# A change to a kernel

A Trainium2 kernel in Tile for eight cores. Each change is traced through the code before it is run; then its result is given, and at the end why.

## The inputs

From the reference program:

~~~python
kernel_name = 'mk_xattn_seq_d1_seqx_r4_71632c'
~~~

The reference program's inputs, by name, type and shape, before any split over the cores:

~~~text
x: bfloat16 [8, 512, 256]
ctx_1024: bfloat16 [8, 512, 256]
L0_xattn_Wq: bfloat16 [256, 256]
L0_xattn_bq: bfloat16 [256]
L0_xattn_Wk: bfloat16 [256, 256]
L0_xattn_bk: bfloat16 [256]
L0_xattn_Wv: bfloat16 [256, 256]
L0_xattn_bv: bfloat16 [256]
L0_xattn_Wo: bfloat16 [256, 256]
L0_xattn_bo: bfloat16 [256]
L0_xattn_ln1_g: bfloat16 [256]
L0_xattn_ln1_b: bfloat16 [256]
L0_xattn_W1: bfloat16 [256, 1024]
L0_xattn_b1: bfloat16 [1024]
L0_xattn_W2: bfloat16 [1024, 256]
L0_xattn_b2: bfloat16 [256]
L0_xattn_ln2_g: bfloat16 [256]
L0_xattn_ln2_b: bfloat16 [256]
~~~

## The kernel

This version passes the check below.

~~~python
import contextlib
import concourse.bass as bass
import concourse.tile as tile
from concourse import mybir
from concourse.masks import make_identity
from concourse.replica_groups import get_cc_xor_peer_info
F32 = mybir.dt.float32
BF16 = mybir.dt.bfloat16
I32 = mybir.dt.int32
ACT = mybir.ActivationFunctionType
ALU = mybir.AluOpType
ET = mybir.EngineType
S, D, H, DK, FF = 512, 256, 16, 16, 1024
QT = 4
GROUP = [list(range(8))]
N_ARMS = 128
def input_shard_spec():
    b8 = (("core_a", "core_b", "hbm"), None, None)
    return {"x": b8, "ctx_1024": b8}
def kernel(tc, ins, outs):
    nc = tc.nc
    out = outs[0]
    W = {k[len("L0_xattn_"):]: v for k, v in ins.items() if k.startswith("L0_")}
    x, ctx = ins["x"], ins["ctx_1024"]
    with (
        tc.sbuf_pool(name="const", bufs=1) as cp,
        tc.sbuf_pool(name="probs", bufs=8) as pp,
        tc.sbuf_pool(name="work", bufs=2) as wp,
        tc.psum_pool(name="ps_s", bufs=2) as ps_s,
        tc.psum_pool(name="ps_pv", bufs=1) as ps_pv,
        tc.psum_pool(name="ps_m", bufs=3) as ps_m,
    ):
        rows_fed = [0]
        def mm(out_, lhsT, rhs, **kw):
            rows_fed[0] += rhs.free_size() * lhsT.shape[0] // 128
            return nc.tensor.matmul(out_, lhsT, rhs, **kw)
        def tp(out_, in_, idn):
            rows_fed[0] += in_.shape[0]
            return nc.tensor.transpose(out_, in_, idn)
        def const(shape, dt, name):
            return cp.tile(shape, dt, name=name)
        stack = contextlib.ExitStack()
        stack.enter_context(tc.manual_schedule(engines={ET.PE, ET.Activation, ET.Pool, ET.DVE}))
        wq = const([128, 2, D], BF16, "wq")
        wk = const([128, 2, D], BF16, "wk")
        wv = const([128, 2, D], BF16, "wv")
        wo = const([128, 2, D], BF16, "wo")
        w1 = const([128, 2, FF], BF16, "w1")
        w2 = const([128, 8, D], BF16, "w2")
        cT = const([128, 2, S], BF16, "cT")
        xT = const([128, 2, S], BF16, "xT")
        cols_r = const([16, 128], BF16, "cols_r")
        brow = const([128, D], BF16, "brow")
        bvb = const([128, D], BF16, "bvb")
        gb2 = const([128, 2 * D], BF16, "gb2")
        warm = const([128, 512], BF16, "warm")
        nc.vector.memset(warm[:], 0.0)
        nc.vector.memset(brow[:], 0.0)
        ident = const([128, 128], BF16, "ident")
        orow = const([128, 256], BF16, "orow")
        nc.vector.memset(orow[:], 0.0)
        nc.vector.memset(orow[0:1, :], 1.0)
        def kp(w):
            return w[:, :].rearrange("(k p) n -> p k n", p=128)
        def load_all(eng, dst, n):
            eng.dma_start(out=dst, in_=W[n][:].partition_broadcast(128))
        x_sb = const([128, QT - 1, D], BF16, "x_sb")
        bob = const([128, D], BF16, "bob")
        g1b = const([128, D], BF16, "g1b")
        b1b = const([128, D], BF16, "b1b")
        cols_at = {}
        def load_cols_r(eng, n, k):
            at = cols_at[n] = sum(w for _, w in cols_at.values()), k
            eng.dma_start(out=cols_r[at[0]:at[0] + k, :], in_=W[n][:].rearrange("(k p) -> k p", p=128))
        nc.sync.dma_start_transpose(out=cT[:, :, 0:128], in_=ctx[0, 0:128, :])
        nc.scalar.dma_start(out=x_sb[:, 0, :], in_=x[0, 0:128, :])
        nc.scalar.dma_start(out=wk[:], in_=kp(W["Wk"]))
        nc.gpsimd.dma_start(out=wq[:], in_=kp(W["Wq"]))
        make_identity(nc, ident[:])
        pidx = const([128, 1], I32, "pidx")
        nc.gpsimd.iota(pidx[:], pattern=[[0, 1]], base=0, channel_multiplier=1)
        nc.gpsimd.dma_start(out=brow[0:1, :], in_=W["bq"][:].rearrange("(o n) -> o n", o=1))
        nc.gpsimd.dma_start(out=wv[:], in_=kp(W["Wv"]))
        load_all(nc.gpsimd, bvb[:], "bv")
        for src, dst in ((ctx, cT), (x, xT)):
            nc.sync.dma_start_transpose(out=dst[:, :, 128:], in_=src[0, 128:, :])
        for n, k in (("b1", 8), ("b2", 2), ("bo", 2), ("ln1_g", 2), ("ln1_b", 2)):
            load_cols_r(nc.sync, n, k)
        nc.sync.dma_start(out=x_sb[:, 1:, :], in_=x[0, 128:384, :].rearrange("(t p) d -> p t d", p=128))
        load_all(nc.gpsimd, bob[:], "bo")
        nc.sync.dma_start(out=wo[:], in_=kp(W["Wo"]))
        nc.sync.dma_start(out=w1[:], in_=kp(W["W1"]))
        nc.sync.dma_start(out=w2[:], in_=kp(W["W2"]))
        load_all(nc.sync, g1b[:], "ln1_g")
        load_all(nc.sync, b1b[:], "ln1_b")
        load_all(nc.sync, gb2[:, 0:D], "ln2_g")
        load_all(nc.sync, gb2[:, D:], "ln2_b")
        warm_o = const([1, 1], F32, "warm_o")
        nc.scalar.activation(warm_o[:], orow[0:1, 0:1], ACT.Exp)
        nc.vector.tensor_single_scalar(pidx[:], pidx[:], 16, op=ALU.bitwise_and)
        m_odd = const([128, 1], F32, "m_odd")
        m_even = const([128, 1], F32, "m_even")
        nc.vector.tensor_scalar(m_odd[:], pidx[:], 0.0, None, op0=ALU.is_gt)
        nc.vector.tensor_scalar(m_even[:], pidx[:], 0.0, None, op0=ALU.is_equal)
        first = const([128, 128], BF16, "first")
        nc.vector.memset(first[:], 0.0)
        nc.vector.memset(first[0:1, 0:1], 1.0)
        lrow = const([128, H, DK + 1], BF16, "lrow")
        nc.vector.memset(lrow[:], 0.0)
        nc.vector.memset(lrow[:, :, DK:DK + 1], 1.0)
        v_aug = const([128, QT, H, DK + 1], BF16, "v_aug")
        nc.vector.memset(v_aug[:, :, :, DK:DK + 1], 1.0)
        neghalf = const([128, 1], F32, "neghalf")
        nc.vector.memset(neghalf[:], -0.5)
        eps = const([128, 1], F32, "eps")
        nc.vector.memset(eps[:], 1e-5)
        xb = const([128, QT - 1, D], BF16, "xb")
        xbT = const([128, 2, 128], BF16, "xbT")
        kM = const([128, 2, 2, 256], BF16, "kM")
        kT = const([128, 2, S], BF16, "kT")
        qT = const([128, 2, S], BF16, "qT")
        qbd = const([128, 2, 8, 256], BF16, "qbd")
        nc.gpsimd.memset(qbd[:].rearrange("p t h q -> p (t h q)").bitcast(F32), 0.0)
        cols = const([128, 16], F32, "cols")
        b1f = const([128, 8], BF16, "b1f")
        nb1 = const([128, 8], F32, "nb1")
        cc_b = const([128, 2], BF16, "cc_b")
        cbc = const([128, D], BF16, "cbc")
        bcb = const([128, D], BF16, "bcb")
        b2_c, bo_c, g1_c, b1_c = (cols[:, 8 + 2 * i:10 + 2 * i] for i in range(4))
        o_sb = const([128, QT, D], BF16, "o_sb")
        gath = const([128, QT, 7, D], BF16, "gath")
        def layer_norm_stats(y, on_act):
            st = wp.tile([128, 6], F32, tag="st", name="st")
            nc.vector.bn_stats(st[:], y)
            mv = wp.tile([128, 2], F32, tag="mv", name="mv")
            nc.vector.bn_aggr(mv[:], st[:])
            ve = wp.tile([128, 1], F32, tag="ve", name="ve")
            rs = wp.tile([128, 1], F32, tag="rs", name="rs")
            if on_act:
                nc.scalar.activation(rs[:], mv[:, 1:2], ACT.Abs_reciprocal_sqrt, bias=eps[:])
            else:
                nc.gpsimd.tensor_scalar(ve[:], mv[:, 1:2], 1e-5, None, op0=ALU.add)
                nc.gpsimd.tensor_tensor(rs[:], ve[:], neghalf[:], op=ALU.pow)
            return mv[:, 0:1], rs[:]
        halves = [
            (qt, kb, half)
            for qt in range(QT)
            for kb in [qt, *range(qt)]
            for half in range(2)
        ]
        sc_t, p_t, pv_t, masks = {}, {}, {}, {}
        def scores(i):
            qt, kb, half = halves[i]
            qs = slice(qt * 128, (qt + 1) * 128)
            sc = ps_s.tile([128, 2, 4, 128], F32, tag="s", name="sc")
            ks = slice(kb * 128, (kb + 1) * 128)
            if qt < 2:
                for te in range(4):
                    for j in range(2):
                        g = half * 2 + j
                        r = slice(32 * g, 32 * g + 32)
                        mm(sc[:, j, te, :], kM[r, te % 2, te // 2, ks], qT[r, te // 2, qs], start=True, stop=True)
            else:
                for j in range(2):
                    mm(sc[:, j], kT[:, half, ks],
                       qbd[:, half, j * 4:j * 4 + 4, (qt - 2) * 128:(qt - 1) * 128], start=True, stop=True)
            sc_t[i] = sc
        def probs(i):
            qt, kb, half = halves[i]
            p = pp.tile([128, 2, 4, 128], BF16, tag="p", name="p")
            nc.scalar.activation(p[:], sc_t.pop(i)[:], ACT.Exp, scale=0.25)
            p_t[i] = p
        def mask(i):
            qt, kb, half = halves[i]
            if kb == qt:
                pf = p_t[i][:].rearrange("p a b q -> p (a b) q")
                masks[i] = nc.gpsimd.affine_select(
                    out=pf, in_=pf, compare_op=ALU.is_gt, fill=0.0, base=0,
                    pattern=[[0, 8], [1, 128]], channel_multiplier=-1,
                )
        ready = sorted(range(len(halves)), key=lambda i: (halves[i][0], i + (3 if halves[i][0] == halves[i][1] else 1), i))
        ready_at = {i: i + (3 if halves[i][0] == halves[i][1] else 1) for i in ready}
        def values(i):
            qt, kb, half = halves[i]
            if qt not in pv_t:
                pv_t[qt] = ps_pv.tile([128, H, DK + 1], F32, tag="pv", name="pv")
                mm(pv_t[qt][:], (first if qt == 0 else warm[:, 0:128])[:], lrow[:], start=True, stop=False)
            pv, p = pv_t[qt], p_t.pop(i)
            last = i == [r for r in ready if halves[r][0] == qt][-1]
            for j in range(2):
                for te in range(4):
                    h = (te // 2) * 8 + 2 * (half * 2 + j) + te % 2 if qt < 2 else half * 8 + j * 4 + te
                    mm(
                        pv[:, h, :], p[:, j, te, :], v_aug[:, kb, h, :],
                        start=False, stop=last and j == 1 and te == 3,
                    )
            return last
        def tail(qt):
            last_qt = qt == QT - 1
            qs = slice(qt * 128, (qt + 1) * 128)
            pv = pv_t.pop(qt)
            if last_qt:
                nc.scalar.activation(warm_o[:], orow[0:1, 0:1], ACT.Abs_reciprocal_sqrt)
            rec = wp.tile([128, H, 1], F32, tag="rec", name="rec")
            nc.vector.reciprocal(rec[:], pv[:, :, DK:DK + 1])
            cx = wp.tile([128, H, DK], BF16, tag="cx", name="cx")
            nc.vector.tensor_tensor(cx[:], pv[:, :, 0:DK], rec[:].to_broadcast([128, H, DK]), op=ALU.mult)
            yield
            pt = ps_m.tile([128, 2, 128], BF16, tag="m", name="ptc")
            cxf = cx[:].rearrange("p h d -> p (h d)")
            for k in range(2):
                tp(pt[:, k, :], cxf[:, k * 128:(k + 1) * 128], ident[:])
            cxT = wp.tile([128, 2, 128], BF16, tag="cxT", name="cxT")
            if last_qt:
                nc.vector.tensor_copy(cxT[:, 0, :], pt[:, 0, :])
                nc.scalar.copy(cxT[:, 1, :], pt[:, 1, :])
            else:
                nc.vector.tensor_copy(cxT[:], pt[:])
            yield
            y = ps_m.tile([128, D], F32, tag="m", name="y")
            if last_qt:
                for k in range(2):
                    mm(y[:, k * 128:(k + 1) * 128], xbT[:, k, :], ident[:], start=k == 0, stop=False)
            for k in range(2):
                mm(y[:], cxT[:, k, :], wo[:, k, :], start=not last_qt and k == 0, stop=k == 1)
            if last_qt:
                y_sb = y
            else:
                y_sb = wp.tile([128, D], BF16, tag="y_sb", name="y_sb")
                nc.vector.tensor_tensor(y_sb[:], y[:], xb[:, qt, :], op=ALU.add)
            mu, rs = layer_norm_stats(y_sb[:], last_qt)
            yield
            yield
            xh = wp.tile([128, D], BF16, tag="xh", name="xh")
            nc.vector.tensor_scalar(xh[:], y_sb[:], mu, rs, op0=ALU.subtract, op1=ALU.mult)
            yield
            pt2 = ps_m.tile([128, 2, 128], BF16, tag="m", name="pt2")
            for k in range(2):
                tp(pt2[:, k, :], xh[:, k * 128:(k + 1) * 128], ident[:])
            x1T = wp.tile([128, 2, 128], BF16, tag="x1T", name="x1T")
            for k in range(2):
                if last_qt and k:
                    nc.scalar.activation(x1T[:, k, :], pt2[:, k, :], ACT.Identity, scale=g1_c[:, k:k + 1], bias=b1_c[:, k:k + 1])
                else:
                    nc.vector.tensor_scalar(x1T[:, k, :], pt2[:, k, :], g1_c[:, k:k + 1], b1_c[:, k:k + 1], op0=ALU.mult, op1=ALU.add)
            yield
            if not last_qt:
                x1c = wp.tile([128, D], BF16, tag="x1c", name="x1c")
                nc.gpsimd.tensor_tensor(x1c[:], xh[:], g1b[:], op=ALU.mult)
                nc.gpsimd.tensor_tensor(x1c[:], x1c[:], bcb[:], op=ALU.add)
            hT = wp.tile([128, 8, 128], BF16, tag="hT", name="hT")
            for half in range(2):
                ph = ps_m.tile([128, 4, 128], F32, tag="m", name="ph")
                for f4 in range(4):
                    f = half * 4 + f4
                    for k in range(2):
                        mm(ph[:, f4, :], w1[:, k, f * 128:(f + 1) * 128], x1T[:, k, :], start=k == 0, stop=k == 1)
                nc.vector.tensor_tensor(
                    hT[:, half * 4:half * 4 + 4, :], ph[:],
                    nb1[:, half * 4:half * 4 + 4].unsqueeze(2).to_broadcast([128, 4, 128]), op=ALU.max,
                )
                yield
                yield
            z = ps_m.tile([128, D], F32, tag="m", name="z")
            if last_qt:
                mm(z[:], ident[:], cbc[:], start=True, stop=False)
                for k in range(2):
                    mm(z[:, k * 128:(k + 1) * 128], x1T[:, k, :], ident[:], start=False, stop=False)
            for f in range(8):
                mm(z[:], hT[:, f, :], w2[:, f, :], start=not last_qt and f == 0, stop=f == 7)
                if f == 3:
                    yield
                    yield
            t1 = wp.tile([128, D], BF16, tag="t1", name="t1")
            if last_qt:
                mu2, rs2 = layer_norm_stats(z[:], True)
                nc.vector.scalar_tensor_tensor(t1[:], z[:], mu2, gb2[:, 0:D], op0=ALU.subtract, op1=ALU.mult)
                nc.vector.scalar_tensor_tensor(o_sb[:, qt, :], t1[:], rs2, gb2[:, D:], op0=ALU.mult, op1=ALU.add)
                return
            z_sb = wp.tile([128, D], BF16, tag="z_sb", name="z_sb")
            nc.vector.tensor_tensor(z_sb[:], z[:], x1c[:], op=ALU.add)
            mu2, rs2 = layer_norm_stats(z_sb[:], False)
            nc.vector.scalar_tensor_tensor(t1[:], z_sb[:], mu2, gb2[:, 0:D], op0=ALU.subtract, op1=ALU.mult)
            yield
            yield
            nc.vector.scalar_tensor_tensor(o_sb[:, qt, :], t1[:], rs2, gb2[:, D:], op0=ALU.mult, op1=ALU.add)
        def send(cc, slot, q0, q1):
            n = q1 - q0
            for arm in tc.SwitchCoreId([ET.Pool, ET.SP], n=N_ARMS):
                rank = arm.logical % 8
                if rank:
                    to = get_cc_xor_peer_info(arm.logical, rank, node_id_4=arm.node_id_4)
                    for q in range(q0, q1):
                        cc.remote_dma(
                            gath[:, q, rank - 1, :], o_sb[:, q, :], remote_sem=cc.sems[slot],
                            pid=to.peer_pid, routing_id=to.peer_routing_id, dma_engine_mask=to.peer_dma_mask,
                        )
                else:
                    cc.wait_entry_barrier(synchronizes=[])
                    inc = sum(
                        get_cc_xor_peer_info(arm.logical + r, r, node_id_4=arm.node_id_4).peer_dma_mask.bit_count()
                        for r in range(1, 8)
                    )
                    for q in range(q0, q1):
                        nc.sync.dma_start(out=out[0, q * 128:(q + 1) * 128, :], in_=o_sb[:, q, :])
                    cc.wait_inc(cc.sems[slot], inc * n, acquire=[gath[:, q0:q1, :, :]])
                    for q in range(q0, q1):
                        nc.sync.dma_start(
                            out=out[1:8, q * 128:(q + 1) * 128, :].rearrange("r p d -> p r d"), in_=gath[:, q, :, :])
        with stack:
            def dummy(n):
                wps = ps_m.tile([128, 512], F32, tag="m", name="wps")
                for _ in range(n):
                    mm(wps[:], warm[:, 0:128], warm[:], start=True, stop=True)
            def fill(n):
                if n > 0:
                    wps = ps_m.tile([128, 512], F32, tag="m", name="wps")
                    while n > 0:
                        w_ = min(512, -(-n // 64) * 64)
                        mm(wps[:, 0:w_], warm[:, 0:128], warm[:, 0:w_], start=True, stop=True)
                        n -= w_
            def q_proj(ks):
                n = ks.stop - ks.start
                pq = ps_m.tile([128, 2, n], F32, tag="m", name="pq")
                for t in range(2):
                    for k in range(2):
                        mm(pq[:, t, :], wq[:, k, t * 128:(t + 1) * 128], xT[:, k, ks], start=k == 0, stop=False)
                    mm(pq[:, t, :], brow[:, t * 128:(t + 1) * 128], orow[:, 0:n], start=False, stop=True)
                nc.vector.tensor_copy(qT[:, :, ks], pq[:])
            def k_proj(ks):
                pk = ps_m.tile([128, 2, ks.stop - ks.start], F32, tag="m", name="pk")
                for t in range(2):
                    for k in range(2):
                        mm(pk[:, t, :], wk[:, k, t * 128:(t + 1) * 128], cT[:, k, ks], start=k == 0, stop=k == 1)
                return pk
            def kq0():
                ks = slice(0, 128)
                px = ps_m.tile([128, 2, 128], BF16, tag="m", name="px")
                for k in range(2):
                    tp(px[:, k, :], x_sb[:, 0, k * 128:(k + 1) * 128], ident[:])
                nc.vector.tensor_copy(xT[:, :, ks], px[:])
                pk = k_proj(ks)
                nc.vector.tensor_scalar(kM[:, 0, :, ks], pk[:], m_even[:], None, op0=ALU.mult)
                nc.scalar.mul(kM[:, 1, :, ks], pk[:], m_odd[:])
                q_proj(ks)
                nc.vector.tensor_copy(kT[:, :, ks], pk[:])
            def kq1():
                ks = slice(128, 256)
                pk = k_proj(ks)
                nc.vector.tensor_copy(kT[:, :, ks], pk[:])
                nc.vector.tensor_scalar(kM[:, 0, :, ks], kT[:, :, ks], m_even[:], None, op0=ALU.mult)
                nc.vector.tensor_scalar(kM[:, 1, :, ks], kT[:, :, ks], m_odd[:], None, op0=ALU.mult)
                q_proj(ks)
            def q23():
                q_proj(slice(256, 512))
                for h in range(8):
                    r = slice(16 * h, 16 * h + 16)
                    nc.sync.dma_start(out=qbd[r, :, h, :], in_=qT[r, :, 256:])
            def k23():
                ks = slice(256, 512)
                nc.vector.tensor_copy(kT[:, :, ks], k_proj(ks)[:])
            def v_proj(kb):
                pv = ps_m.tile([128, D], F32, tag="m", name="pvp")
                for k in range(2):
                    mm(pv[:], cT[:, k, kb * 128:(kb + 1) * 128], wv[:, k, :], start=k == 0, stop=k == 1)
                nc.vector.tensor_tensor(
                    v_aug[:, kb, :, 0:DK], pv[:].rearrange("p (h d) -> p h d", h=H),
                    bvb[:].rearrange("p (h d) -> p h d", h=H), op=ALU.add)
            def load_cols():
                pc = ps_m.tile([128, 16], BF16, tag="m", name="pc")
                tp(pc[:], cols_r[:], ident[0:16, 0:16])
                nc.vector.tensor_copy(cols[:], pc[:])
                nc.vector.tensor_copy(b1f[:], pc[:, 0:8])
                nc.vector.tensor_scalar(nb1[:], pc[:, 0:8], -1.0, None, op0=ALU.mult)
                for k in range(2):
                    nc.vector.tensor_scalar(xbT[:, k, :], xT[:, k, 384:], bo_c[:, k:k + 1], None, op0=ALU.add)
                nc.gpsimd.tensor_tensor(xb[:], x_sb[:], bob[:].unsqueeze(1).to_broadcast([128, QT - 1, D]), op=ALU.add)
            def fold_b1():
                pc2 = ps_m.tile([128, 2], F32, tag="m", name="pc2")
                for k in range(2):
                    for f in range(8):
                        mm(pc2[:, k:k + 1], w2[:, f, k * 128:(k + 1) * 128], b1f[:, f:f + 1], start=f == 0, stop=f == 7)
                nc.vector.tensor_tensor(cc_b[:], pc2[:], b2_c, op=ALU.add)
            def fold_row():
                pr = ps_m.tile([128, D], F32, tag="m", name="pr")
                for k in range(2):
                    mm(pr[:, k * 128:(k + 1) * 128], cc_b[:, k:k + 1].to_broadcast([128, 128]), ident[:], start=True, stop=True)
                nc.vector.tensor_copy(cbc[:], pr[:])
                nc.gpsimd.tensor_tensor(bcb[:], cbc[:], b1b[:], op=ALU.add)
            dummy(6)
            kq0()
            dummy(1)
            scores(0)
            kq1()
            scores(1)
            extra = {
                0: q23, 1: lambda: (v_proj(0), fill(256)), 2: lambda: (k23(), load_cols()), 3: lambda: (v_proj(1), fill(256)),
                4: lambda: (fill(256), fold_b1()), 5: lambda: fill(512), 6: fold_row, 7: lambda: v_proj(2), 12: lambda: v_proj(3),
            }
            tails = []
            pending = list(ready)
            opens_at = {0: 0}
            def step():
                for t in tails[:]:
                    if next(t, "end") == "end":
                        tails.remove(t)
            def slot(i):
                if i < len(halves):
                    probs(i)
                if i:
                    mask(i - 1)
                if 0 < i < len(halves) - 1:
                    scores(i + 1)
                step()
                if i in extra:
                    extra[i]()
                n = 0
                while pending and max(ready_at[pending[0]], opens_at.get(halves[pending[0]][0], 99)) <= i and (n < 2 or i == len(halves)):
                    q = pending.pop(0)
                    n += 1
                    if values(q):
                        tails.append(tail(halves[q][0]))
                        opens_at[halves[q][0] + 1] = i + 2
                step()
            for i in range(14):
                slot(i)
        tc.hold_ready_signals(GROUP, behind=masks[12].ins)
        with tc.collective(replica_groups=GROUP, shared_outs=[gath[:]], sems=2) as cc:
            with tc.manual_schedule(engines={ET.PE, ET.Activation, ET.Pool, ET.DVE}):
                for i in range(14, len(halves) + 1):
                    slot(i)
                while len(tails) > 1:
                    step()
            send(cc, 0, 0, 3)
            with tc.manual_schedule(engines={ET.PE, ET.Activation, ET.Pool, ET.DVE}):
                while tails:
                    step()
            send(cc, 1, 3, 4)
~~~

## The check

Each version is built for the chip and then run in the instruction-level simulator with its race detector on. The run must end, and the outputs must be finite and agree with the reference within bounds. A version can fail by a data race, a semaphore race, a deadlock, NaN or inf, wrong values, a read of memory that it has not written, or a refusal by the build. The simulator fills memory that was never written with NaN and refuses most reads of bytes that still belong to an earlier tile. Tile gives a tile its slot at its first write; tiles of one tag take their slots in the order in which the code first writes them, while other ready work may be reordered; a deadlock over slots is found when the kernel is built.

## Change 1, to the kernel above

~~~diff
--- before.py
+++ after.py
@@ -90,11 +90,6 @@
         load_all(nc.gpsimd, bob[:], "bo")
         nc.sync.dma_start(out=wo[:], in_=kp(W["Wo"]))
         nc.sync.dma_start(out=w1[:], in_=kp(W["W1"]))
-        nc.sync.dma_start(out=w2[:], in_=kp(W["W2"]))
-        load_all(nc.sync, g1b[:], "ln1_g")
-        load_all(nc.sync, b1b[:], "ln1_b")
-        load_all(nc.sync, gb2[:, 0:D], "ln2_g")
-        load_all(nc.sync, gb2[:, D:], "ln2_b")
         warm_o = const([1, 1], F32, "warm_o")
         nc.scalar.activation(warm_o[:], orow[0:1, 0:1], ACT.Exp)
         nc.vector.tensor_single_scalar(pidx[:], pidx[:], 16, op=ALU.bitwise_and)
@@ -116,7 +111,7 @@
         nc.vector.memset(eps[:], 1e-5)
         xb = const([128, QT - 1, D], BF16, "xb")
         xbT = const([128, 2, 128], BF16, "xbT")
-        kM = const([128, 2, 2, 256], BF16, "kM")
+        kM = const([128, 2, 2, 384], BF16, "kM")
         kT = const([128, 2, S], BF16, "kT")
         qT = const([128, 2, S], BF16, "qT")
         qbd = const([128, 2, 8, 256], BF16, "qbd")
@@ -149,13 +144,14 @@
             for kb in [qt, *range(qt)]
             for half in range(2)
         ]
+        N_ROW_TILED = 8
         sc_t, p_t, pv_t, masks = {}, {}, {}, {}
         def scores(i):
             qt, kb, half = halves[i]
             qs = slice(qt * 128, (qt + 1) * 128)
             sc = ps_s.tile([128, 2, 4, 128], F32, tag="s", name="sc")
             ks = slice(kb * 128, (kb + 1) * 128)
-            if qt < 2:
+            if i < N_ROW_TILED:
                 for te in range(4):
                     for j in range(2):
                         g = half * 2 + j
@@ -190,7 +186,7 @@
             last = i == [r for r in ready if halves[r][0] == qt][-1]
             for j in range(2):
                 for te in range(4):
-                    h = (te // 2) * 8 + 2 * (half * 2 + j) + te % 2 if qt < 2 else half * 8 + j * 4 + te
+                    h = (te // 2) * 8 + 2 * (half * 2 + j) + te % 2 if i < N_ROW_TILED else half * 8 + j * 4 + te
                     mm(
                         pv[:, h, :], p[:, j, te, :], v_aug[:, kb, h, :],
                         start=False, stop=last and j == 1 and te == 3,
@@ -248,7 +244,6 @@
             if not last_qt:
                 x1c = wp.tile([128, D], BF16, tag="x1c", name="x1c")
                 nc.gpsimd.tensor_tensor(x1c[:], xh[:], g1b[:], op=ALU.mult)
-                nc.gpsimd.tensor_tensor(x1c[:], x1c[:], bcb[:], op=ALU.add)
             hT = wp.tile([128, 8, 128], BF16, tag="hT", name="hT")
             for half in range(2):
                 ph = ps_m.tile([128, 4, 128], F32, tag="m", name="ph")
@@ -271,6 +266,8 @@
                 mm(z[:], hT[:, f, :], w2[:, f, :], start=not last_qt and f == 0, stop=f == 7)
                 if f == 3:
                     yield
+                    if not last_qt:
+                        nc.gpsimd.tensor_tensor(x1c[:], x1c[:], bcb[:], op=ALU.add)
                     yield
             t1 = wp.tile([128, D], BF16, tag="t1", name="t1")
             if last_qt:
@@ -356,10 +353,18 @@
                 q_proj(slice(256, 512))
                 for h in range(8):
                     r = slice(16 * h, 16 * h + 16)
-                    nc.sync.dma_start(out=qbd[r, :, h, :], in_=qT[r, :, 256:])
+                    (nc.gpsimd if h % 2 else nc.sync).dma_start(out=qbd[r, :, h, :], in_=qT[r, :, 256:])
+                nc.sync.dma_start(out=w2[:], in_=kp(W["W2"]))
+                load_all(nc.sync, g1b[:], "ln1_g")
+                load_all(nc.sync, b1b[:], "ln1_b")
+                load_all(nc.sync, gb2[:, 0:D], "ln2_g")
+                load_all(nc.sync, gb2[:, D:], "ln2_b")
             def k23():
                 ks = slice(256, 512)
                 nc.vector.tensor_copy(kT[:, :, ks], k_proj(ks)[:])
+                ks = slice(256, 384)
+                nc.vector.tensor_scalar(kM[:, 0, :, ks], kT[:, :, ks], m_even[:], None, op0=ALU.mult)
+                nc.vector.tensor_scalar(kM[:, 1, :, ks], kT[:, :, ks], m_odd[:], None, op0=ALU.mult)
             def v_proj(kb):
                 pv = ps_m.tile([128, D], F32, tag="m", name="pvp")
                 for k in range(2):
@@ -396,7 +401,7 @@
             scores(1)
             extra = {
                 0: q23, 1: lambda: (v_proj(0), fill(256)), 2: lambda: (k23(), load_cols()), 3: lambda: (v_proj(1), fill(256)),
-                4: lambda: (fill(256), fold_b1()), 5: lambda: fill(512), 6: fold_row, 7: lambda: v_proj(2), 12: lambda: v_proj(3),
+                4: lambda: fill(512), 5: lambda: fill(512), 6: lambda: v_proj(2), 7: fold_b1, 8: fold_row, 12: lambda: v_proj(3),
             }
             tails = []
             pending = list(ready)
~~~

### Trace

1. Hunks in order.
(a) The loads of `w2`, `g1b`, `b1b` and both halves of `gb2` leave the preamble's SP queue.
(b) `kM` grows from 256 to 384 in its last dimension.
(c) `N_ROW_TILED = 8`; `scores` tests `i < N_ROW_TILED` in place of `qt < 2`.
(d) `values` makes the same substitution in its head index.
(e) The Pool add of `bcb` into `x1c` leaves the place after the multiply.
(f) That add reappears between the two yields at `f == 3`.
(g) In `q23`, odd `h` copies into `qbd` go to the Pool queue, and the five loads of (a) follow on SP.
(h) `k23` writes `kM` for columns 256:384.
(i) `extra`: slot 4 becomes `fill(512)`, `v_proj(2)` moves 7 to 6, `fold_b1` 4 to 7, `fold_row` 6 to 8.

2. Moved loads. `q23` is `extra[0]`, traced in slot 0. Readers: `w2` in `fold_b1` (slot 7) and in tails; `g1b` in a tail's x1c multiply; `b1b` in `fold_row` (slot 8); `gb2` at the end of tails. Every reader is traced after slot 0, so Tile sees a write and then a read. Could SP's queue form a cycle, since the loads may sit behind `qbd` copies that wait for `qT`? The producer of `qT[:, :, 256:]` needs `xT`, `wq`, `brow` and `orow`, none of them from these loads. The cycle does not exist.

3. Which halves change path? `halves` gives qt0: 0,1; qt1: 2,3 (kb1), 4,5 (kb0); qt2: 6,7 (kb2), 8,9 (kb0), 10,11 (kb1); qt3: 12..19. The old test covered 0..5 and the new covers 0..7, so only the diagonal of qt2 changes. It reads `kM[r, te % 2, te // 2, 256:384]` and `qT[r, te // 2, 256:384]`. The last column is 384, exactly the new extent. No larger kb is row-tiled.

4. Are those bytes written first? `scores(i + 1)` runs in slot i, so scores(6) is traced in slot 5 and scores(7) in slot 6. `k23` runs in slot 2: `kT[:, :, 256:512]` from PSUM, then `kM[:, 0, :, ks]` and `kM[:, 1, :, ks]` with `ks = slice(256, 384)`. `qT[:, :, 256:]` comes from slot 0. Both precede. The two new DVE instructions have one SBUF tensor input each plus a float32 [128,1] scalar, all starting at partition 0, so the quadrant hazard does not arise. The read of `kT` just after its write on the same engine needs a semaphore; Tile supplies it.

5. Does the head map agree when one `pv` mixes both layouts? For i=6 (half 0), `h` is 0,1,8,9 for j=0 and 2,3,10,11 for j=1; for i=7, 4,5,12,13 and 6,7,14,15. All sixteen appear once for kb=2. For i=8 (half 0), `half * 8 + j * 4 + te` gives 0..7, and i=9 gives 8..15. `values(q)` passes the half's own index, so the branch matches that of `scores`. On the row-tiled side partition 32g+16·parity of plane t holds head 8t+2g+parity, which is what `h` names, and `m_odd`/`m_even` zero the other head's rows. The sums land per head. The mask pattern `[[0, 8], [1, 128]]` treats all eight heads alike.

6. PSUM under row tiles. `sc[:, j]` is 4·128·4 = 2048 bytes, one bank. For a fixed half, j=0 uses row group half·2 and j=1 the next, so each bank gets a single row group. The Trainium skill's PSUM page warns of two row tiles writing one bank at once; here that does not occur within a tile. Across tiles, scores(8) takes the slot of scores(6) only after the Exp of 6 has read it, which itself follows the matmuls of 6. Closed.

7. `qbd` copies on two queues. h=1 writes partitions 16:32 and h=2 partitions 32:48; the regions are disjoint, and the shape [16, 2, 256] with the partition in dim 0 is legal for a DMA. Both are plain bf16 copies. The Pool memset of `qbd` precedes them in the trace, so Tile orders it. First reader: scores(8), in slot 7, after all eight. The DMA page says issuing engines do not order DMAs against each other; the reader depends on each copy through Tile's tracked writes, not on queue order.

8. Can Pool's manual order now lock? Pool holds the h-odd issues before mask(0). They wait for DVE's copy of `pq`, which waits for PE, which waits for `brow` and `wq` issued earlier on Pool, and for earlier DVE work. Nothing upstream needs mask(0) or a later Pool instruction. It only costs time.

9. Does `bcb` exist before its moved read? The values schedule: slot 3 pops half 0, slot 4 pops half 1, so tail(0) starts in slot 4's closing step. Segments then run two per slot: slot 5 has 2,3; slot 6 has 4,5; slot 7 has 6,7; slot 8 has 8,9; slot 9 has 10,11; slot 10 has 12,13. The multiply by `g1b` is segment 7 (end of slot 7). At the old place the add would read `bcb` in slot 7, before `fold_row` in slot 8. The new place is segment 12, mid slot 10, after slot 8. `z_sb` reads `x1c` in segment 13, after the add. For qt1, started at slot 7, the add is in slot 13; for qt2 it is later. The last tail skips it and defines no `x1c`. Closed.

10. Other moved extras. `fold_b1` (slot 7) needs `b1f` and `b2_c` from slot 2, and `fold_row` (slot 8) needs `cc_b` from slot 7: in order. `cbc` is read only by tail(3). `v_proj(2)` in slot 6 precedes values(6) in slot 9. `masks[12]` is still set in slot 13.

11. Slots. `ps_m` has three; `z` of tail(0) is held from the end of slot 9 to the end of slot 10. Between lies tail(1)'s segment 6 with one `pt2`, and no extra in slot 10. For tail(1), `z` spans the end of slot 12 to the end of slot 13, with tail(2)'s `ptc` between; `v_proj(3)` comes earlier in slot 12. The fold tiles are written and read at once. `x1c` of tail(1) is first written at the end of slot 10, after tail(0)'s `z_sb`, and there are two slots. `kM` adds 1 KiB per partition, small. No cycle found.

12. Weighing: the riskiest access is the `bcb` read, closed by the add standing after the first `yield` at `f == 3`, two slots past `fold_row`. Next is `kM` 256:384, closed by the two writes in `k23`. No fault remains; the forecast is a pass.

Verdict before the run: it passes the check (chance of passing: 90 in 100).

### Result

The version passed the check.

## Why change 1 passed

A near version read memory that it had not written, or went out of bounds:

~~~text
concourse.bass_interp.WorkerFailure: Worker process crashed during simulation: 1 (exit code 1), 2 (exit code 1), 3 (exit code 1), 4 (exit code 1), 5 (exit code 1), 6 (exit code 1), 7 (exit code 1), 8 (exit code 1)
Worker 1 raised RuntimeError: Attempt to read data for sbuf tensor bcb_192 (id: 45) accessed memory that's uninitialized
(The other workers' errors are in this exception's `raised`, and on stderr.)
~~~

From that version to this one:

~~~diff
--- before.py
+++ after.py
@@ -245,5 +245,4 @@
                 x1c = wp.tile([128, D], BF16, tag="x1c", name="x1c")
                 nc.gpsimd.tensor_tensor(x1c[:], xh[:], g1b[:], op=ALU.mult)
-                nc.gpsimd.tensor_tensor(x1c[:], x1c[:], bcb[:], op=ALU.add)
             hT = wp.tile([128, 8, 128], BF16, tag="hT", name="hT")
             for half in range(2):
@@ -268,4 +267,6 @@
                 if f == 3:
                     yield
+                    if not last_qt:
+                        nc.gpsimd.tensor_tensor(x1c[:], x1c[:], bcb[:], op=ALU.add)
                     yield
             t1 = wp.tile([128, D], BF16, tag="t1", name="t1")
@@ -401,5 +402,5 @@
             extra = {
                 0: q23, 1: lambda: (v_proj(0), fill(256)), 2: lambda: (k23(), load_cols()), 3: lambda: (v_proj(1), fill(256)),
-                4: lambda: fill(512), 5: lambda: fill(512), 6: lambda: v_proj(2), 8: fold_b1, 9: fold_row, 12: lambda: v_proj(3),
+                4: lambda: fill(512), 5: lambda: fill(512), 6: lambda: v_proj(2), 7: fold_b1, 8: fold_row, 12: lambda: v_proj(3),
             }
             tails = []
~~~

The place most easily broken is the Pool read of `bcb`, because the change moves `fold_row`, its only writer, from slot 6 to slot 8. The first tail starts in slot 4 with one segment and then advances two per slot. The multiply by `g1b` is segment 7, in the closing step of slot 7. At its old place, right after that multiply, the add of `bcb` would be traced in slot 7, before `fold_row` runs. The change puts the add after the first `yield` under `if f == 3:`, which is segment 12, in the opening step of slot 10. That is two slots after the write, and `z_sb` reads `x1c` one segment later.

The near version kept the add in segment 7 and had `8: fold_b1, 9: fold_row`. Its message names exactly this buffer: "sbuf tensor bcb_192 ... accessed memory that's uninitialized". Moving `fold_row` one slot earlier alone would still leave slot 8 after slot 7 (not run). The later add alone would come in slot 10, after `fold_row` in slot 9 (not run). So the deferred add decides, and the earlier fold widens the margin. The rule comes from the code and the message: a read waits only for writers that are traced before it, so one traced later cannot fill the tile for it. The passing kernel before the change was protected by `6: fold_row`.

On a chip. No chip run of this version is shown, and a pass in the simulator leaves that open.

The trace in hindsight. The forecast was right. Step 9 decided it: it placed the `g1b` multiply in slot 7, `fold_row` in slot 8 and the moved add in slot 10; all three recount correctly, and the near version's message confirms the danger it tested. Step 10 is false in "`cbc` is read only by tail(3)": `fold_row` itself reads it in `nc.gpsimd.tensor_tensor(bcb[:], cbc[:], b1b[:], op=ALU.add)`, right after writing it, so nothing breaks. The pass settles, for the simulator, the doubts over slots in step 11 and over Pool's order in step 8.

To carry over. When a fold that fills a constant is moved to a later slot of a hand-ordered schedule, count the generator's yields to find the slot of the first tail's read, and check that the writer is traced before it.
